# A change to a kernel

A Trainium2 kernel in Tile for eight cores. Each change is traced through the code before it is run; then its result is given, and at the end why.

## The inputs

From the reference program:

~~~python
kernel_name = 'mk_early_fusion_d1_tok_img768_r4_4321bd'
~~~

The reference program's inputs, by name, type and shape, before any split over the cores:

~~~text
x: bfloat16 [4, 3, 64, 64]
txt: bfloat16 [4, 128, 192]
L0_tok_conv_w: bfloat16 [192, 3, 4, 4]
L0_tok_conv_b: bfloat16 [192]
L0_tok_k_w: bfloat16 [96, 192]
L0_tok_k_b: bfloat16 [96]
L0_tok_v_w: bfloat16 [96, 192]
L0_tok_v_b: bfloat16 [96]
L0_tok_q_w: bfloat16 [96, 192]
L0_tok_q_b: bfloat16 [96]
L0_tok_proj_w: bfloat16 [192, 96]
L0_tok_proj_b: bfloat16 [192]
L0_attn_Wqkv: bfloat16 [192, 576]
L0_attn_bqkv: bfloat16 [576]
L0_attn_Wb1: bfloat16 [192, 128]
L0_attn_Wb2: bfloat16 [128, 60]
L0_attn_temperature: bfloat16 [1]
L0_attn_Wproj: bfloat16 [192, 192]
L0_attn_bproj: bfloat16 [192]
L0_attn_ln_w: bfloat16 [192]
L0_attn_ln_b: bfloat16 [192]
L0_attn_mn_w: bfloat16 [16]
L0_attn_mn_b: bfloat16 [16]
L0_ffn_router_w: bfloat16 [8, 192]
L0_ffn_w1: bfloat16 [8, 512, 192]
L0_ffn_w2: bfloat16 [8, 192, 512]
~~~

## The kernel

This version passes the check below.

~~~python
from contextlib import ExitStack
import ml_dtypes
import numpy as np
from concourse import bass, mybir
from concourse.kernels.custom_comms.operand import DstId, remote_transfer
from concourse.libnrt import (
    TRN2_NUM_CORES_PER_NODE,
    PhysicalAddress,
    get_dma_mask_from_physical,
    logical_to_physical_core_id,
)
F32 = mybir.dt.float32
BF = mybir.dt.bfloat16
ALU = mybir.AluOpType
ACT = mybir.ActivationFunctionType
AX = mybir.AxisListType
GROUP = [list(range(8))]
EPS = 1e-5
K16 = float(np.sqrt(16.0 * EPS))
KAP = float(np.float32(K16).astype(ml_dtypes.bfloat16))
def input_shard_spec():
    ab = ("core_a", "core_b")
    al = ("core_a", "core_b", "hbm")
    return {
        "x": (ab, None, None, None),
        "txt": (ab, None, None),
        "L0_ffn_w1": (al, None, None),
        "L0_ffn_w2": (al, None, None),
    }
SEND_ENGINES = 8
ARMS = 4
def _to_first(arm):
    node = arm.logical - arm.logical % TRN2_NUM_CORES_PER_NODE
    rel = arm.logical - node
    dst = logical_to_physical_core_id(rel - rel % 8, arm.node_id_4 & 1, trn_type="TRN2")
    free = get_dma_mask_from_physical(arm.pa.phys, dst)
    mine = [e for e in range(16) if free >> e & 1][-SEND_ENGINES:]
    assert len(mine) == SEND_ENGINES
    pa = PhysicalAddress.from_phys(dst)
    return rel % 8, DstId(rid=pa.rid, pnc=pa.pnc), sum(1 << e for e in mine)
def _tables():
    d = np.arange(192)
    blk = np.zeros((192, 12, 17), np.float32)
    blk[d, d // 16, :] = 1.0
    blk = blk.reshape(2, 96, 204).transpose(1, 0, 2).reshape(96, 408)
    m = np.arange(128)[:, None]
    n = np.arange(128)[None, :]
    neg = np.where(m <= n, 0.0, -1e30).astype(np.float32)
    msk = np.where(m <= n, 1.0, 0.0).astype(np.float32)
    p = np.arange(96)
    ev = ((p // 16) % 2 == 0).astype(np.float32)
    den = np.zeros((96, 12, 17), np.float32)
    floor = np.float32(1e-6 * KAP)
    den[0, :, 16] = floor.astype(ml_dtypes.bfloat16)
    den[1, :, 16] = floor - den[0, :, 16]
    low = np.concatenate([blk, ev[:, None], 1.0 - ev[:, None], den.reshape(96, 204)], axis=1)
    low = np.concatenate([low, np.zeros((32, 614), np.float32)], axis=0)
    return np.concatenate([low, np.tile(neg, 4), np.tile(msk, 4)], axis=1)
TOK = ((0, 128), (128, 64), (192, 128), (320, 64))
def kernel(tc, ins, outs):
    nc = tc.nc
    out = outs[0]
    I = {k[3:] if k.startswith("L0_") else k: v[tuple([slice(None)] * len(v.shape))] for k, v in ins.items()}
    cst_np = _tables()
    cst_d = nc.inline_tensor(cst_np.astype(ml_dtypes.bfloat16), name="cst_tab")
    sel_np = np.stack([np.zeros((96, 408), np.float32), cst_np[0:96, 0:408]])
    sel_d = nc.inline_tensor(sel_np.astype(ml_dtypes.bfloat16), name="sel_tab")
    pid = nc.partition_id()
    r = pid % 2
    spid = nc.sync.partition_id()
    nosync = mybir.DependencyInfo(mybir.DependencyClass.NoSync, mybir.DependencyReason.DATA)
    group = {"load": None, "done": []}
    def table(name):
        p = nc.scalar.preload_act_table_set(name)
        for d in group["done"]:
            tc.add_manual_dep(p.ins, d.ins.name, nosync, reason="act table")
        group["load"], group["done"] = p, []
    def act(*a, **k):
        i = nc.scalar.activation(*a, **k)
        tc.add_manual_dep(i.ins, group["load"].ins.name, nosync, reason="act table")
        group["done"].append(i)
        return i
    with (
        ExitStack() as stack,
        tc.sbuf_pool(name="w", bufs=1) as wp,
        tc.sbuf_pool(name="a", bufs=1) as ap,
        tc.psum_pool(name="ps", bufs=5) as pp,
        tc.psum_pool(name="pd", bufs=1) as pd,
        tc.psum_pool(name="pw", bufs=2) as pq2,
    ):
        def ps(name, pool=pp):
            t = pool.tile([128, 512], F32, name=name, tag="ps" if pool is pp else "pw")
            return t
        def psb(name, pool=pp):
            t = pool.tile([128, 1024], BF, name=name, tag="ps" if pool is pp else "pw")
            return t
        mm = nc.tensor.matmul
        V = nc.vector
        A = nc.scalar
        qw = wp.tile([96, 2, 192], BF, name="qw")
        pw = wp.tile([96, 2, 96], BF, name="pw")
        cw = wp.tile([96, 2, 3, 4, 4], BF, name="cw")
        vw = wp.tile([96, 192], BF, name="vw")
        xp = wp.tile([12, 16, 16, 4], BF, name="xp")
        brow = wp.tile([1, 384], BF, name="brow")
        cb = wp.tile([96, 2], BF, name="cb")
        vb = wp.tile([96, 1], BF, name="vb")
        tx = wp.tile([128, 2, 193], BF, name="tx")
        wq = wp.tile([96, 2, 576], BF, name="wq")
        w1n = wp.tile([128, 4, 192], BF, name="w1n")
        w2n = wp.tile([96, 2, 512], BF, name="w2n")
        lw = wp.tile([96, 2], BF, name="lw")
        lb = wp.tile([96, 2, 97], BF, name="lb")
        bq = wp.tile([1, 576], BF, name="bq")
        wb1 = wp.tile([96, 2, 128], BF, name="wb1")
        wb2 = wp.tile([128, 12, 5], BF, name="wb2")
        cst = wp.tile([128, 1638], BF, name="cst")
        mr = wp.tile([96, 408], BF, name="mr")
        tmp = wp.tile([128, 1], BF, name="tmp")
        wj = wp.tile([96, 2, 192], BF, name="wj")
        mw = wp.tile([96, 1], BF, name="mw")
        mb = wp.tile([96, 97], BF, name="mb")
        bj = wp.tile([1, 192], BF, name="bj")
        rw = wp.tile([8, 192], BF, name="rw")
        x = I["x"]
        def pc(src):
            return src.rearrange("(c p) -> p c", p=96)
        def pcd(src):
            return src.rearrange("(c p) d -> p c d", p=96)
        def xload(eng, c):
            eng.dma_start(
                out=xp[c * 4 : c * 4 + 4].rearrange("p g w s -> p g (w s)"),
                in_=x[0, c].rearrange("(g i) w -> i g w", i=4),
            )
        def rep6(src):
            return src.unsqueeze(0).unsqueeze(2).broadcast_to([6, 16, 1])
        ONE2 = 1.0019378662109375
        def ones(t):
            V.memset(t.bitcast(F32), ONE2)
        stack.enter_context(
            tc.manual_schedule(
                engines={mybir.EngineType.PE, mybir.EngineType.Activation, mybir.EngineType.DVE, mybir.EngineType.SP}
            )
        )
        OWN = (slice(0, 128), slice(128, 192))
        ROW = (slice(0, 128), slice(0, 64))
        table("exp_and_others")
        ident = wp.tile([128, 128], BF, name="ident")
        nc.gpsimd.memset(ident[:], 0.0)
        nc.gpsimd.affine_select(
            out=ident[:],
            in_=ident[:],
            compare_op=ALU.not_equal,
            fill=1.0,
            base=0,
            pattern=[[-1, 128]],
            channel_multiplier=1,
        )
        cwp = wp.tile([96, 2, 4, 32], BF, name="cwp")
        P = wp.tile([128, 256], BF, name="P")
        oh = wp.tile([1, 128], BF, name="oh")
        oh96 = wp.tile([1, 97], BF, name="oh96")
        cbp = wp.tile([96, 2, 128], BF, name="cbp")
        vbp = wp.tile([96, 128], BF, name="vbp")
        kc = wp.tile([128, 3], F32, name="kc")
        Wp = wp.tile([97, 2, 576], BF, name="Wp")
        wvr = wp.tile([97, 2, 192], F32, name="wvr")
        wt1 = wp.tile([96, 1024], BF, name="wt1")
        wt2 = wp.tile([128, 768], BF, name="wt2")
        wall1 = wp.tile([96, 8, 1024], BF, name="wall1")
        wall2 = wp.tile([128, 8, 768], BF, name="wall2")
        onef = wp.tile([1, 128], F32, name="onef")
        mv = ap.tile([128, 4, 2], F32, name="mv")
        Vv = ap.tile([128, 2, 193], BF, name="Vv")
        xnT = ap.tile([97, 2, 448], BF, name="xnT")
        gv = ap.tile([128, 2, 12, 17], BF, name="gv")
        gvo = ap.tile([128, 2, 12, 17], BF, name="gvo")
        oT = ap.tile([97, 2, 192], BF, name="oT")
        aT = ap.tile([128, 2, 320], BF, name="aT")
        us = ap.tile([128, 448], BF, name="us")
        kf = ap.tile([96, 2, 256], BF, name="kf")
        kn = ap.tile([128, 2, 192], BF, name="kn")
        kno = ap.tile([128, 192], BF, name="kno")
        h2 = ap.tile([128, 2, 192], F32, name="h2")
        dm = wp.tile([128, 256], BF, name="dm")
        V.memset(dm[:], 0.0)
        V.memset(aT[:, :, 256:320], 0.0)
        V.memset(cwp[:], 0.0)
        ones(P[:])
        V.memset(oh[:], 0.0)
        V.memset(oh[:, 12:13], 1.0)
        V.memset(oh96[:], 0.0)
        V.memset(oh96[:, 96:97], 1.0)
        V.memset(lb[:], 0.0)
        V.memset(mb[:], 0.0)
        V.memset(vbp[:], 0.0)
        V.memset(cbp[:], 0.0)
        V.memset(kc[:, 0:1], EPS)
        V.memset(kc[:, 1:2], EPS * EPS)
        V.memset(kc[:, 2:3], -1.0)
        V.memset(onef[:], 1.0)
        V.memset(tx[0:64, 0, 0:192], 0.0)
        V.memset(tx[0:64, 0, 192:193], 0.0)
        V.memset(tx[64:128, 0, 192:193], 1.0)
        V.memset(tx[64:128, 1, 0:192], 0.0)
        V.memset(Vv[:, :, 192:193], 1.0)
        V.memset(gv[:, :, :, 16], KAP)
        V.memset(gvo[:, :, :, 16], KAP)
        two = wp.tile([96, 128], BF, name="two")
        V.memset(two[:], 0.0)
        V.memset(two[0:2, :], 1.0)
        V.memset(wvr[96:97, 1, :], 0.0)
        dum = pd.tile([128, 512], F32, name="dum")
        def warm(n):
            for _ in range(n):
                mm(dum[:, 0:256], dm[:, 0:128], dm[:], start=True, stop=True)
        S, Q, G = nc.sync, nc.scalar, nc.gpsimd
        S.dma_start(out=qw[:, 0, :], in_=I["tok_q_w"][:, :])
        Q.dma_start(out=qw[:, 1, :], in_=I["tok_k_w"][:, :])
        S.dma_start(out=cw[:], in_=I["tok_conv_w"].rearrange("(c p) a i j -> p c a i j", p=96))
        xload(Q, 0)
        S.dma_start(out=brow[:, 0:96], in_=I["tok_q_b"].unsqueeze(0))
        Q.dma_start(out=brow[:, 96:192], in_=I["tok_k_b"].unsqueeze(0))
        xload(S, 1)
        xload(Q, 2)
        G.dma_start(out=cb[:], in_=pc(I["tok_conv_b"]))
        G.dma_start(out=pw[:], in_=pcd(I["tok_proj_w"]))
        G.dma_start(out=vw[:], in_=I["tok_v_w"][:, :])
        S.dma_start(out=brow[:, 192:384], in_=I["tok_proj_b"].unsqueeze(0))
        S.dma_start(out=vb[:], in_=pc(I["tok_v_b"]))
        S.dma_start(out=tx[0:64, 1, 0:192], in_=I["txt"][0, 64:128, :])
        S.dma_start(out=tx[64:128, 0, 0:192], in_=I["txt"][0, 0:64, :])
        S.dma_start(out=wq[:], in_=pcd(I["attn_Wqkv"]))
        S.dma_start(out=lb[:, :, 96], in_=pc(I["attn_ln_b"]))
        S.dma_start(out=lw[:], in_=pc(I["attn_ln_w"]))
        S.dma_start(out=bq[:], in_=I["attn_bqkv"].unsqueeze(0))
        G.dma_start(out=mr[:], in_=sel_d[bass.ds(r, 1), :, :].rearrange("o p f -> (o p) f"))
        S.dma_start(out=wj[:], in_=pcd(I["attn_Wproj"]))
        S.dma_start(out=mw[:], in_=rep6(I["attn_mn_w"]))
        S.dma_start(out=mb[:, 96:97], in_=rep6(I["attn_mn_b"]))
        S.dma_start(out=bj[:], in_=I["attn_bproj"].unsqueeze(0))
        S.dma_start(out=rw[:], in_=I["ffn_router_w"][:, :])
        S.dma_start(out=w1n[:], in_=I["ffn_w1"][0].rearrange("(p t) h -> p t h", t=4))
        S.dma_start(out=wb1[:], in_=pcd(I["attn_Wb1"]))
        S.dma_start(out=wb2[:], in_=I["attn_Wb2"].rearrange("p (h k) -> p h k", k=5))
        S.dma_start(out=tmp[:], in_=I["attn_temperature"].unsqueeze(0).broadcast_to([128, 1]))
        S.dma_start(out=cst[:], in_=cst_d[:, :])
        S.dma_start(out=w2n[:], in_=I["ffn_w2"][0].rearrange("(c p) i -> p c i", p=96))
        got = [nc.dram_tensor(f"got{t}", [8, 128 >> t, 192], BF) for t in range(2)]
        for t in range(2):
            S.dma_start(
                out=got[t].rearrange("r p d -> (r p) d").rearrange("(p a) d -> p a d", p=128),
                in_=dm[:, 0:192].unsqueeze(1).broadcast_to([128, 8 >> t, 192]),
            )
        pt = psb("pt")
        ptv = pt[0:96, 0:384].rearrange("p (a d) -> p a d", d=96)
        warm(10)
        for k in range(2):
            for c in range(2):
                nc.tensor.transpose(ptv[:, 2 * c + k, :], qw[:, k, c * 96 : c * 96 + 96], ident[0:96, 0:96])
        wT = wp.tile([96, 4, 96], BF, name="wT")
        V.tensor_copy(wT[:], ptv)
        V.tensor_copy(cwp[:, :, :, 0:12].rearrange("p c j a -> p c a j"), cw[:].rearrange("p c a i j -> p c (a i) j"))
        cwv = [cwp[:, c].rearrange("p j a -> p (j a)") for c in range(2)]
        V.tensor_copy(cbp[:, :, 12:13], cb[:].unsqueeze(2))
        pq = ps("pq")
        warm(4)
        for c in range(2):
            mm(pq[:, 0:192], cwv[c], wT[:, 2 * c : 2 * c + 2, :], start=c == 0, stop=False)
        for c in range(2):
            mm(pq[:, 0:192], cbp[:, c], wT[:, 2 * c : 2 * c + 2, :], start=False, stop=False)
        mm(pq[:, 0:192], oh[:], brow[:, 0:192], start=False, stop=True)
        pt2 = psb("pt2", pq2)
        for c in range(2):
            nc.tensor.transpose(pt2[0:96, c * 96 : c * 96 + 96], pw[:, c, :], ident[0:96, 0:96])
        wqk = wp.tile([128, 2, 192], BF, name="wqk")
        wvp = wp.tile([128, 192], BF, name="wvp")
        wTp = wp.tile([96, 192], BF, name="wTp")
        A.copy(wqk[:, 0, :], pq[:, 0:192])
        for j, eng in enumerate((V.tensor_copy, V.tensor_copy, A.copy, nc.gpsimd.tensor_copy)):
            eng(P[32 * j : 32 * j + 12, :].rearrange("p (g w) -> p g w", g=16), xp[:, :, :, j])
        V.tensor_copy(wTp[:], pt2[0:96, 0:192])
        V.tensor_tensor(out=wqk[:, 1, :], in0=pq[:, 0:192], in1=wqk[:, 0, :], op=ALU.subtract)
        V.tensor_copy(cwp[:, :, 0, 12:13], cb[:].unsqueeze(2))
        V.tensor_copy(vbp[:, 12:13], vb[:])
        pqk = [ps("pqq"), ps("pqk")]
        for s in range(2):
            for k in range(2):
                mm(pqk[k][0:96, 0:256], wqk[:, s, k * 96 : k * 96 + 96], P[:], start=s == 0, stop=s == 1)
        pv = ps("pv", pq2)
        for c in range(2):
            mm(pv[0:96, c * 192 : c * 192 + 192], vw[:, c * 96 : c * 96 + 96], wTp[:], start=True, stop=True)
        warm(3)
        qT = ap.tile([96, 256], F32, name="qT")
        kT = ap.tile([96, 256], F32, name="kT")
        sc = float(1.0 / np.sqrt(96.0))
        A.activation(qT[:], pqk[0][0:96, 0:256], ACT.Copy, scale=sc)
        V.tensor_copy(kT[:], pqk[1][0:96, 0:256])
        vpt = wp.tile([96, 2, 192], BF, name="vpt")
        A.copy(vpt[:], pv[0:96, 0:384].rearrange("p (c d) -> p c d", c=2))
        st = ap.tile([128, 4, 6], F32, name="st")
        S2 = ap.tile([128, 4], F32, name="S2")
        V.memset(S2[:, 3:4], 1.0)
        V.bn_stats(out=st[:, 3, :], in_=tx[:, 1, 0:192])
        V.bn_aggr(out=mv[:, 3, :], in_=st[:, 3, :])
        nmx = ap.tile([128, 2], F32, name="nmx")
        Pm = ap.tile([128, 2, 256], BF, name="Pm")
        for i in range(2):
            sv = ps(f"s{i}")[:, 0:256]
            mm(sv, qT[:, i * 128 : i * 128 + 128], kT[:], start=True, stop=True)
            V.tensor_reduce(nmx[:, i : i + 1], sv, axis=AX.X, op=ALU.max, negate=True)
            act(Pm[:, i, :], sv, ACT.Exp, bias=nmx[:, i : i + 1])
        pvp = ps("pvp", pq2)
        for c in range(2):
            mm(pvp[:, 0:192], cwv[c], vpt[:, c, :], start=c == 0, stop=False)
        mm(pvp[:, 0:192], vbp[:], wTp[:], start=False, stop=False)
        mm(pvp[:, 0:192], oh[:], brow[:, 192:384], start=False, stop=True)
        V.tensor_copy(wvp[:], pvp[:, 0:192])
        pas = [psb("pa0"), psb("pa1")]
        def paT(i):
            for m in range(2):
                nc.tensor.transpose(pas[i][:, m * 128 : m * 128 + 128], Pm[:, i, m * 128 : m * 128 + 128], ident[:])
            V.tensor_copy(
                aT[:, :, i * 128 : i * 128 + 128], pas[i][:, 0:256].rearrange("p (m n) -> p m n", m=2)
            )
        def bqrow(p, lo, w):
            for c in range(2):
                mm(p[0:97, 0:w], lb[:, c, :], wq[:, c, lo : lo + w], start=c == 0, stop=False)
            mm(p[0:97, 0:w], oh96[:], bq[:, lo : lo + w], start=False, stop=True)
        paT(0)
        pvv = ps("pvv")
        pbv = ps("pbv")
        for m in range(2):
            mm(pvv[:, m * 192 : m * 192 + 192], P[:, m * 128 : m * 128 + 128], wvp[:], start=True, stop=True)
        paT(1)
        warm(3)
        A.copy(Vv[:, :, 0:192], pvv[:, 0:384].rearrange("p (m d) -> p m d", m=2))
        table("abs_reciprocal_sqrt_and_small")
        uab = [ps("ua"), ps("ub")]
        u = [uab[i // 2][:, 256 * (i % 2) : 256 * (i % 2) + 193] for i in range(3)]
        mm(u[2], ident[:], tx[:, 0, :], start=True, stop=False, skip_group_check=True)
        for i in range(3):
            n0 = TOK[i][0]
            for m in range(2):
                mm(
                    u[i],
                    aT[:, m, n0 : n0 + 128],
                    Vv[:, m, :],
                    start=m == 0 and i < 2,
                    stop=m == 1,
                    skip_group_check=True,
                )
        bqrow(pbv, 384, 192)
        wjp = wp.tile([97, 2, 192], BF, name="wjp")
        rT = wp.tile([96, 2, 8], BF, name="rT")
        pbj = ps("pbj", pq2)
        for c in range(2):
            mm(pbj[0:97, 0:192], mb[:], wj[:, c, :], start=c == 0, stop=False)
        mm(pbj[0:97, 0:192], oh96[:], bj[:], start=False, stop=True)
        for c in range(2):
            mm(pbj[0:96, 192 + c * 8 : 200 + c * 8], rw[:, c * 96 : c * 96 + 96], ident[0:8, 0:8], start=True, stop=True)
        pbk = ps("pbk")
        bqrow(pbk, 0, 384)
        A.activation(wvr[96:97, 0, :], pbv[96:97, 0:192], ACT.Copy, scale=0.5 * KAP / K16)
        def spread(src, dst):
            with tc.collective(replica_groups=GROUP, shared_outs=[dst[:]], sems=1) as cc:
                inc = cc.remote_dma_broadcast_einops(dst[:], src[:], remote_sem=cc.sems[0], repeat="R p f -> S p R f")
                cc.wait_inc(cc.sems[0], inc, acquire=[dst[:]])
        pw1 = psb("pw1", pq2)
        for c in range(2):
            for t in range(4):
                nc.tensor.transpose(
                    pw1[0:96, c * 512 + t * 128 : c * 512 + t * 128 + 128], w1n[:, t, c * 96 : c * 96 + 96], ident[:]
                )
        warm(4)
        lwf = wp.tile([96, 2, 2], F32, name="lwf")
        def onesp(t):
            return nc.gpsimd.memset(t.bitcast(F32), ONE2)
        nc.gpsimd.memset(Wp[96:97, 1, 0:384], 1.0)
        for c in range(2):
            onesp(xnT[96:97, c, 0:384])
        nc.gpsimd.memset(xnT[:, :, 384:448], 0.0)
        nc.gpsimd.memset(us[:, 384:448], 0.0)
        nc.gpsimd.memset(kf[:, :, 192:256], 0.0)
        identf = wp.tile([128, 128], F32, name="identf")
        nc.gpsimd.tensor_copy(identf[:], ident[:])
        nc.gpsimd.memset(kn[64:128, 1, :], 0.0)
        nc.gpsimd.memset(h2[64:128, 1, :], 0.0)
        onesp(oT[96:97, :, :].rearrange("p c n -> p (c n)"))
        nc.gpsimd.tensor_copy(lwf[:, 0, :], lw[:])
        nc.gpsimd.tensor_scalar(lwf[:, 1, :], lw[:], 0.5 * KAP / K16, None, op0=ALU.mult)
        for c in range(2):
            nc.gpsimd.tensor_scalar(wvr[0:96, c, :], wq[:, c, 384:576], lwf[:, 1, c : c + 1], None, op0=ALU.mult)
        for c in range(2):
            nc.gpsimd.tensor_scalar(Wp[0:96, c, 0:384], wq[:, c, 0:384], lwf[:, 0, c : c + 1], None, op0=ALU.mult)
        wm = wp.tile([97, 2, 12], F32, name="wm")
        wh = wp.tile([97, 2, 12, 8], F32, name="wh")
        wv = wvr[:].rearrange("p c (h e) -> p c h e", e=16)
        nc.gpsimd.tensor_tensor(out=wh[:], in0=wv[:, :, :, 0:8], in1=wv[:, :, :, 8:16], op=ALU.add)
        for k in (4, 2):
            nc.gpsimd.tensor_tensor(out=wh[:, :, :, 0:k], in0=wh[:, :, :, 0:k], in1=wh[:, :, :, k : 2 * k], op=ALU.add)
        nc.gpsimd.tensor_tensor(out=wm[:], in0=wh[:, :, :, 0], in1=wh[:, :, :, 1], op=ALU.add)
        nc.gpsimd.tensor_scalar(wm[:], wm[:], -1.0 / 16.0, None, op0=ALU.mult)
        for c in range(2):
            last = nc.gpsimd.tensor_tensor(
                out=Wp[:, c, 384:576].rearrange("p (h e) -> p h e", e=16),
                in0=wm[:, c].unsqueeze(2).broadcast_to([97, 12, 16]),
                in1=wv[:, c],
                op=ALU.add,
            )
        def later(i, j=None):
            tc.add_manual_dep(i.ins, (j or last).ins.name, nosync, reason="pool order")
        neg = cst[:, 614:1126].rearrange("p (a n) -> p a n", a=4)
        msk = cst[:, 1126:1638].rearrange("p (a n) -> p a n", a=4)
        vr = ap.tile([128, 2, 4], F32, name="vr")
        rd = ap.tile([128, 2, 4], F32, name="rd")
        nb = ap.tile([128, 4], F32, name="nb")
        rs = ap.tile([128, 4], F32, name="rs")
        x1 = ap.tile([128, 4, 192], BF, name="x1")
        xn = ap.tile([128, 4, 192], BF, name="xn")
        def squares(b):
            n = 2 - b
            A.activation(
                S2[:, 2 * b : 2 * b + n],
                uab[b][:, :].rearrange("p (i f) -> p i f", f=256)[:, 0:n, 192],
                ACT.Square,
            )
        for i in (0, 1, 2):
            V.bn_stats(out=st[:, i, :], in_=u[i][:, 0:192])
            if i == 1:
                squares(0)
        squares(1)
        A.copy(wjp[96:97, 0, :], pbj[96:97, 0:192])
        A.copy(rT[:], pbj[0:96, 192:208].rearrange("p (c e) -> p c e", c=2))
        act(rs[:], S2[:], ACT.Abs_reciprocal_sqrt)
        for i in (0, 1, 2):
            V.bn_aggr(out=mv[:, i, :], in_=st[:, i, :])
        V.scalar_tensor_tensor(out=vr[:, 0, :], in0=S2[:], scalar=EPS, in1=mv[:, :, 1], op0=ALU.mult, op1=ALU.add)
        V.scalar_tensor_tensor(out=vr[:, 1, :], in0=vr[:, 0, :], scalar=EPS, in1=mv[:, :, 1], op0=ALU.mult, op1=ALU.add)
        act(rd[:], vr[:], ACT.Abs_reciprocal_sqrt)
        V.scalar_tensor_tensor(out=nb[:], in0=mv[:, :, 0], scalar=-1.0, in1=rd[:, 0, :], op0=ALU.mult, op1=ALU.mult)
        for i in (3, 2):
            src = u[i][:, 0:192] if i == 2 else tx[:, 1, 0:192]
            A.activation(x1[:, i, :], src, ACT.Identity, scale=rd[:, 0, i : i + 1], bias=nb[:, i : i + 1])
        gg = ap.tile([128, 4], F32, name="gg")
        V.tensor_tensor(out=gg[:], in0=rd[:, 1, :], in1=vr[:, 0, :], op=ALU.mult)
        for i in (1, 0):
            if i == 0:
                V.tensor_tensor(out=gg[:], in0=gg[:], in1=rd[:, 0, :], op=ALU.mult)
            V.tensor_scalar(
                x1[:, i, :], u[i][:, 0:192], mv[:, i, 0:1], rd[:, 0, i : i + 1], op0=ALU.subtract, op1=ALU.mult
            )
        for i in (1, 3, 0, 2):
            V.tensor_scalar(xn[:, i, :], x1[:, i, :], gg[:, i : i + 1], None, op0=ALU.mult)
        table("exp_and_others")
        x1T = ap.tile([96, 2, 384], BF, name="x1T")
        px = [psb("px"), psb("px")]
        def pxT(k, src, i):
            for c in range(2):
                n0 = c * 384 + TOK[i][0]
                nc.tensor.transpose(px[k][0:96, n0 : n0 + 128], src[:, i, c * 96 : c * 96 + 96], ident[:])
        for i in (1, 3, 0, 2):
            pxT(0, x1, i)
        for i in (1, 3, 0, 2):
            pxT(1, xn, i)
        warm(3)
        w2p = wp.tile([128, 4, 12], BF, name="w2p")
        for k, (s_, f_) in enumerate(((0, 0.25), (2, 0.25), (1, 0.5), (3, 0.5))):
            wlast = nc.gpsimd.tensor_scalar(w2p[:, k, :], wb2[:, :, s_], f_, None, op0=ALU.mult)
            later(wlast)
        tcl = wp.tile([128, 1], F32, name="tcl")
        later(nc.gpsimd.tensor_scalar(tcl[:], tmp[:], 0.1, 2.0, op0=ALU.max, op1=ALU.min), wlast)
        nc.gpsimd.tensor_scalar(tcl[:], tcl[:], 0.5, None, op0=ALU.mult)
        mskf = wp.tile([96, 2], F32, name="mskf")
        later(nc.gpsimd.tensor_copy(mskf[:], cst[0:96, 408:410]), wlast)
        for c in range(2):
            V.tensor_copy(x1T[:, c, :], px[0][0:96, c * 384 : c * 384 + 384])
        pss = ps("pss")
        for c in range(2):
            mm(pss[:, 0:384], wb1[:, c, :], x1T[:, c, :], start=c == 0, stop=c == 1)
        h = ap.tile([128, 4, 192], F32, name="h")
        def resid(b):
            V.tensor_tensor(
                out=h[:, 2 * b : 2 * b + 2, :],
                in0=uab[b][:, :].rearrange("p (i f) -> p i f", f=256)[:, :, 0:192],
                in1=rs[:, 2 * b : 2 * b + 2].unsqueeze(2).broadcast_to([128, 2, 192]),
                op=ALU.mult,
            )
        A.copy(Wp[96:97, 0, 0:384], pbk[96:97, 0:384])
        A.activation(h[:, 2, :], u[2][:, 0:192], ACT.Copy, scale=rs[:, 2:3])
        later(nc.gpsimd.tensor_copy(h[:, 3, :], tx[:, 1, 0:192]), wlast)
        th = ap.tile([128, 384], BF, name="th")
        act(th[:], pss[:, 0:384], ACT.Tanh, scale=0.5)
        V.tensor_copy(xnT[0:96, :, 0:384], px[1][0:96, 0:768].rearrange("p (c n) -> p c n", c=2))
        V.tensor_copy(wt1[:], pw1[0:96, 0:1024])
        spread(wt1, wall1)
        V.scalar_tensor_tensor(out=us[:, 0:384], in0=th[:], scalar=1.0, in1=pss[:, 0:384], op0=ALU.add, op1=ALU.mult)
        own = xnT[:, :, bass.ds(r * 192, 192)]
        qf = ap.tile([96, 2, 192], BF, name="qf")
        qp = ap.tile([96, 2, 2, 192], BF, name="qp")
        T = ap.tile([128, 4, 4, 12], F32, name="T")
        du = ap.tile([128, 4, 12], F32, name="du")
        def elu1(out_, src, shape, name):
            e = ap.tile(shape, BF, name=name)
            act(e[:], src, ACT.Exp, bias=kc[0 : shape[0], 2:3])
            V.scalar_tensor_tensor(out=out_, in0=e[:], scalar=1.0, in1=src, op0=ALU.min, op1=ALU.max)
        def qk(f, base):
            pk = ps("pk")
            for co in range(2):
                for ci in range(2):
                    mm(
                        pk[0:96, co * 192 : co * 192 + 192],
                        Wp[:, ci, base + co * 96 : base + co * 96 + 96],
                        own[:, ci, :],
                        start=ci == 0,
                        stop=ci == 1,
                    )
            return pk[0:96, 0:384].rearrange("p (c n) -> p c n", c=2)
        pkq = qk(qf, 0)
        elu1(qf[:], pkq, [96, 2, 192], "eq")
        pkk = qk(kf, 192)
        def tok(dst, src, lo):
            for c in range(2):
                mm(dst, src(c), Wp[:, c, lo : lo + 192], start=c == 0, stop=c == 1)
        pk01 = ps("pk01")
        for i in range(2):
            tok(pk01[:, i * 192 : i * 192 + 192], lambda c: xnT[:, c, i * 128 : i * 128 + 128], 192)
        warm(2)
        ppm = ps("ppm")
        for i in range(4):
            mm(ppm[:, i * 48 : i * 48 + 48], us[:, TOK[i][0] : TOK[i][0] + 128], w2p[:], start=True, stop=True)
        elu1(kf[:, :, 0:192], pkk, [96, 2, 192], "ek")
        for s in range(2):
            V.tensor_scalar(qp[:, :, s, :], qf[:], mskf[:, s : s + 1], None, op0=ALU.mult)
        en = ap.tile([128, 2, 192], BF, name="en")
        act(en[:], pk01[:, 0:384].rearrange("p (i n) -> p i n", i=2), ACT.Exp, bias=kc[:, 2:3])
        act(T[:], ppm[:, 0:192].rearrange("p (i k h) -> p i k h", i=4, k=4), ACT.Tanh)
        table("silu_and_others")
        am = ap.tile([128, 4, 12], F32, name="am")
        a0 = ap.tile([128, 4, 12], F32, name="a0")
        AT = [ap.tile([128, 3, 4, 128 >> t], BF, name=f"AT{t}") for t in range(2)]
        pcs = {}
        def negs(t, g):
            w = 128 >> t
            pcs[t, g] = ps("pc", pq2 if t == 1 else pp)
            mm(pcs[t, g][:, 0 : 4 * w], ident[:], neg[:, :, 0:w], start=True, stop=False, skip_group_check=True)
        def scores(t, g):
            w = 128 >> t
            masked = (t, g) in pcs
            if not masked:
                pcs[t, g] = ps("pc")
            for c in range(2):
                mm(
                    pcs[t, g][:, c * 2 * w : (c + 1) * 2 * w],
                    kf[32 * g : 32 * g + 32, c, t * 128 : t * 128 + 128],
                    qp[32 * g : 32 * g + 32, c, :, t * 128 : t * 128 + w],
                    start=not masked,
                    stop=not masked or c == 1,
                    skip_group_check=True,
                )
        def score(t, g, eng):
            w = 128 >> t
            src = pcs[t, g][:, 0 : 4 * w].rearrange("p (a n) -> p a n", a=4)
            if eng == "A":
                A.activation(AT[t][:, g], src, ACT.Relu)
            else:
                V.tensor_tensor(out=AT[t][:, g], in0=src, in1=msk[:, :, 0:w], op=ALU.mult)
        for t, g in ((0, 1), (0, 2), (1, 1), (1, 2)):
            negs(t, g)
        pkt = psb("pkt")
        for c in range(2):
            nc.tensor.transpose(pkt[:, c * 96 : c * 96 + 96], kf[:, c, 0:128], ident[0:96, 0:96])
        V.tensor_tensor(out=du[:], in0=T[:, :, 2, :], in1=T[:, :, 3, :], op=ALU.subtract)
        V.tensor_scalar(a0[:], T[:, :, 0, :], 1.0, None, op0=ALU.add)
        V.scalar_tensor_tensor(out=am[:], in0=T[:, :, 1, :], scalar=1.0, in1=a0[:], op0=ALU.add, op1=ALU.mult)
        for i in range(2):
            w = TOK[i][1]
            V.scalar_tensor_tensor(
                out=kn[0:w, i, :], in0=en[0:w, i, :], scalar=1.0, in1=pk01[0:w, i * 192 : i * 192 + 192], op0=ALU.min, op1=ALU.max
            )
        V.tensor_copy(kno[:], pkt[:, 0:192])
        warm(1)
        for t, g in ((0, 1), (0, 2), (1, 1), (1, 2), (0, 0), (1, 0)):
            scores(t, g)
        pv01, pvo = ps("pv01"), ps("pvo")
        for i in range(2):
            tok(pv01[:, i * 192 : i * 192 + 192], lambda c: xnT[:, c, i * 128 : i * 128 + 128], 384)
        warm(2)
        for i in range(2):
            tok(pvo[:, i * 192 : i * 192 + 192], lambda c: xnT[:, c, bass.ds(r * 192 + i * 128, 128)], 384)
        yy = ap.tile([128, 4, 12], F32, name="yy")
        act(yy[:], du[:], ACT.Sin, scale=1.5707963)
        y2 = ap.tile([128, 4, 12], F32, name="y2")
        V.tensor_tensor(out=y2[:], in0=yy[:], in1=yy[:], op=ALU.mult)
        zz = ap.tile([128, 4, 12], F32, name="zz")
        V.scalar_tensor_tensor(out=zz[:], in0=y2[:], scalar=-0.5, in1=am[:], op0=ALU.add, op1=ALU.mult)
        score(0, 1, "A")
        score(0, 0, "V")
        t1 = ap.tile([128, 4, 12], F32, name="t1")
        act(t1[:], zz[:], ACT.Tanh, scale=-0.5)
        t2 = ap.tile([128, 4, 12], F32, name="t2")
        act(t2[:], t1[:], ACT.Tanh, scale=tcl[:, 0:1])
        pw2 = psb("pw2")
        w2v = w2n[:].rearrange("p c (i t) -> p c t i", t=4)
        for t in range(4):
            for c in range(2):
                nc.tensor.transpose(pw2[:, t * 192 + c * 96 : t * 192 + c * 96 + 96], w2v[:, c, t, :], ident[0:96, 0:96])
        gvf = gv[:].rearrange("p i h e -> p i (h e)")
        gof = gvo[:].rearrange("p i h e -> p i (h e)")
        def gated(dst, gate, src):
            V.scalar_tensor_tensor(
                out=dst[:].rearrange("p i h e -> p (i h) e")[:, :, 0:16],
                in0=gate.rearrange("p i h -> p (i h)").unsqueeze(2).broadcast_to([128, 24, 16]),
                scalar=3.0,
                in1=src[:, 0:384].rearrange("p (a e) -> p a e", e=16),
                op0=ALU.add,
                op1=ALU.mult,
            )
        gated(gv, t2[:, 0:2], pv01)
        gated(gvo, t2[:, bass.ds(r * 2, 2)], pvo)
        score(1, 0, "V")
        for t, g in ((0, 2), (1, 1), (1, 2)):
            score(t, g, "A")
        b0 = ap.tile([96, 2, 204], BF, name="b0")
        b1 = ap.tile([96, 2, 204], BF, name="b1")
        pst = ps("pst", pq2)
        for c in range(2):
            for i in range(2):
                mm(pst[0:96, c * 204 : c * 204 + 204], kn[:, i, c * 96 : c * 96 + 96], gvf[:, i, :], start=i == 0, stop=i == 1)
        V.tensor_tensor(out=b0[:].rearrange("p c f -> p (c f)"), in0=pst[0:96, 0:408], in1=mr[:], op=ALU.mult)
        po = [ps("po0"), ps("po1")]
        for t in range(2):
            mm(po[t][0 : 128 >> t, 0:204], two[:, 0 : 128 >> t], cst[0:96, 410:614], start=True, stop=False, skip_group_check=True)
        pst1 = ps("pst1")
        for c in range(2):
            mm(
                pst1[0:96, c * 204 : c * 204 + 204],
                kno[:, c * 96 : c * 96 + 96],
                gof[:, 0, :],
                start=True,
                stop=True,
            )
        resid(0)
        V.tensor_tensor(out=b1[:].rearrange("p c f -> p (c f)"), in0=pst1[0:96, 0:408], in1=cst[0:96, 0:408], op=ALU.mult)
        ho = ap.tile([128, 2, 192], F32, name="ho")
        nc.gpsimd.tensor_copy(ho[:], h[:, bass.ds(r * 2, 2), :])
        for t in range(2):
            for g in range(3):
                for q_ in range(4):
                    hd = (q_ // 2) * 6 + 2 * g + q_ % 2
                    mm(
                        po[t][0 : 128 >> t, hd * 17 : hd * 17 + 17],
                        AT[t][:, g, q_, :],
                        gof[:, t, hd * 17 : hd * 17 + 17],
                        start=False,
                        stop=False,
                        skip_group_check=True,
                    )
            bs = [b0] if t == 0 else [b0, b1]
            for b in bs:
                for c in range(2):
                    mm(
                        po[t][0 : 128 >> t, 0:204],
                        qf[:, c, OWN[t]],
                        b[:, c, :],
                        start=False,
                        stop=b is bs[-1] and c == 1,
                        skip_group_check=True,
                    )
        table("abs_reciprocal_sqrt_and_small")
        mwf = wp.tile([96, 1], F32, name="mwf")
        tc.add_manual_dep(nc.gpsimd.tensor_copy(mwf[:], mw[:]).ins, wlast.ins.name, nosync, reason="pool order")
        nc.gpsimd.tensor_scalar(wjp[0:96], wj[:], mwf[:, 0:1], None, op0=ALU.mult)
        y = ap.tile([128, 2, 192], BF, name="y")
        yT = ap.tile([96, 2, 256], BF, name="yT")
        o = ap.tile([128, 2, 192], BF, name="o")
        pov = [po[t][0 : 128 >> t, 0:204].rearrange("p (h e) -> p h e", e=17) for t in range(2)]
        sq = ap.tile([128, 2, 12, 17], F32, name="sq")
        sn = ap.tile([128, 2, 12], F32, name="sn")
        rr = ap.tile([128, 2, 12], F32, name="rr")
        for t in range(2):
            A.activation(sq[ROW[t], t], pov[t], ACT.Square)
            V.tensor_reduce(sn[ROW[t], t], sq[ROW[t], t], axis=AX.X, op=ALU.add)
            act(rr[ROW[t], t], sn[ROW[t], t], ACT.Abs_reciprocal_sqrt, scale=1.0 / 16.0)
            V.tensor_tensor(
                out=o[ROW[t], t, :].rearrange("p (h e) -> p h e", e=16),
                in0=pov[t][:, :, 0:16],
                in1=rr[ROW[t], t].unsqueeze(2).broadcast_to([128 >> t, 12, 16]),
                op=ALU.mult,
            )
        ph = [ps("ph0"), ps("ph1", pq2)]
        def base(t):
            w = 128 >> t
            mm(ph[t][0:w, 0:192], identf[:, 0:w], ho[:, t, :], start=True, stop=False, skip_group_check=True)
        for t in range(2):
            base(t)
        pot = [psb("pot0"), psb("pot1")]
        V.tensor_copy(wt2[:], pw2[:, 0:768])
        spread(wt2, wall2)
        mv2 = ap.tile([128, 2, 2], F32, name="mv2")
        st2 = ap.tile([128, 2, 6], F32, name="st2")
        r2 = ap.tile([128, 2], F32, name="r2")
        for t in range(2):
            w = 128 >> t
            for c in range(2):
                nc.tensor.transpose(pot[t][0:96, c * w : c * w + w], o[0:w, t, c * 96 : c * 96 + 96], ident[0:w, 0:w])
            A.copy(oT[0:96, :, OWN[t]], pot[t][0:96, 0 : 256 >> t].rearrange("p (c n) -> p c n", c=2))
            warm(4 - t)
            for c in range(2):
                k = 97 if c == 0 else 96
                mm(
                    ph[t][ROW[t], 0:192],
                    oT[0:k, c, OWN[t]],
                    wjp[0:k, c, :],
                    start=False,
                    stop=c == 1,
                    skip_group_check=True,
                )
        warm(4)
        for t in range(2):
            V.bn_stats(out=st2[ROW[t], t, :], in_=ph[t][ROW[t], 0:192])
        for t in range(2):
            V.bn_aggr(out=mv2[ROW[t], t, :], in_=st2[ROW[t], t, :])
            act(r2[ROW[t], t : t + 1], mv2[ROW[t], t, 1:2], ACT.Abs_reciprocal_sqrt, bias=kc[ROW[t], 0:1])
        table("silu_and_others")
        warm(5)
        pyt = [psb("pyt0", pq2), psb("pyt1")]
        for t in range(2):
            w = 128 >> t
            V.tensor_scalar(
                y[0:w, t, :], ph[t][0:w, 0:192], mv2[0:w, t, 0:1], r2[0:w, t : t + 1], op0=ALU.subtract, op1=ALU.mult
            )
            for c in range(2):
                nc.tensor.transpose(pyt[t][0:96, c * w : c * w + w], y[0:w, t, c * 96 : c * 96 + 96], ident[0:w, 0:w])
        V.tensor_copy(yT[:, :, 0:128], pyt[0][0:96, 0:256].rearrange("p (c n) -> p c n", c=2))
        V.tensor_copy(
            yT[:, :, 128:256].rearrange("p c (a n) -> p c a n", a=2),
            pyt[1][0:96, 0:128].rearrange("p (c n) -> p c n", c=2).unsqueeze(2).broadcast_to([96, 2, 2, 64]),
        )
        for t in range(2):
            A.copy(h2[ROW[t], t, :], ph[t][ROW[t], 0:192])
        warm(3)
        pr = ps("pr", pq2)
        for t in range(2):
            for c in range(2):
                mm(pr[:, t * 8 : t * 8 + 8], yT[:, c, t * 128 : t * 128 + 128], rT[:, c, :], start=c == 0, stop=c == 1)
        hTs = {}
        def up(e):
            hT = ap.tile([128, 4, 192], BF, name="hT", bufs=8)
            for k in range(2):
                pe = ps("pe")
                for j in range(2):
                    it = 2 * k + j
                    for c in range(2):
                        mm(
                            pe[:, j * 192 : j * 192 + 192],
                            wall1[:, e, c * 512 + it * 128 : c * 512 + it * 128 + 128],
                            yT[:, c, 0:192],
                            start=c == 0,
                            stop=c == 1,
                        )
                act(hT[:, 2 * k : 2 * k + 2, :], pe[:, 0:384].rearrange("p (j n) -> p j n", j=2), ACT.Silu)
            hTs[e] = hT
        m8 = ap.tile([128, 2, 8], F32, name="m8")
        zt = ap.tile([128, 2, 8], F32, name="zt")
        dz = ap.tile([128, 2, 8], F32, name="dz")
        ee = ap.tile([128, 2, 8], F32, name="ee")
        se = ap.tile([128, 2], F32, name="se")
        es = ap.tile([128, 2, 8], F32, name="es")
        prv = pr[:, 0:16].rearrange("p (t e) -> p t e", t=2)
        for t in range(2):
            V.max(out=m8[:, t, :], in_=pr[:, t * 8 : t * 8 + 8])
        V.tensor_tensor(out=zt[:], in0=prv, in1=m8[:, :, 0:1].broadcast_to([128, 2, 8]), op=ALU.subtract)
        act(zt[:], zt[:], ACT.Tanh, scale=0.5)
        V.tensor_scalar(dz[:], zt[:], -1.0, 1.0, op0=ALU.mult, op1=ALU.add)
        V.reciprocal(dz[:], dz[:])
        V.scalar_tensor_tensor(out=ee[:], in0=zt[:], scalar=1.0, in1=dz[:], op0=ALU.add, op1=ALU.mult)
        V.tensor_reduce(se[:], ee[:], axis=AX.X, op=ALU.add)
        rz = ap.tile([128, 2], F32, name="rz")
        V.reciprocal(rz[:], se[:])
        for t in range(2):
            V.scalar_tensor_tensor(
                out=es[:, t, :],
                in0=pr[:, t * 8 : t * 8 + 8],
                scalar=m8[:, t, 1:2],
                in1=ee[:, t, :],
                op0=ALU.is_ge,
                op1=ALU.mult,
            )
        up(0)
        up(1)
        up(2)
        pim = ps("pim", pq2)
        for t in range(2):
            mm(pim[0:1, 0:8], rz[ROW[t], t : t + 1], ee[ROW[t], t, :], start=t == 0, stop=t == 1)
        im = ap.tile([1, 8], F32, name="im")
        V.tensor_copy(im[:], pim[0:1, 0:8])
        iall = ap.tile([1, 8, 8], F32, name="iall")
        with tc.collective(replica_groups=GROUP, shared_outs=[iall[:]], sems=1) as cc:
            inc = cc.remote_dma_broadcast_einops(iall[:], im[:], remote_sem=cc.sems[0], repeat="R p f -> S p R f")
            cc.wait_inc(cc.sems[0], inc, acquire=[iall[:]])
        up(3)
        up(4)
        pib = ps("pib", pq2)
        mm(pib[:, 0:64], onef[:], iall[:].rearrange("p r e -> p (r e)"), start=True, stop=True)
        bal = ap.tile([128, 8], F32, name="bal")
        V.tensor_reduce(bal[:], pib[:, 0:64].rearrange("p (r e) -> p e r", r=8), axis=AX.X, op=ALU.add)
        V.tensor_scalar(bal[:], bal[:], 0.1, 0.91, op0=ALU.mult, op1=ALU.add)
        rb = ap.tile([128, 8], F32, name="rb")
        V.reciprocal(rb[:], bal[:])
        gw = ap.tile([128, 2, 8], F32, name="gw")
        dn = ap.tile([128, 2], F32, name="dn")
        V.tensor_tensor(out=gw[:], in0=es[:], in1=rb[:].unsqueeze(1).broadcast_to([128, 2, 8]), op=ALU.mult)
        V.tensor_reduce(dn[:], gw[:], axis=AX.X, op=ALU.add)
        rdn = ap.tile([128, 2], F32, name="rdn")
        V.reciprocal(rdn[:], dn[:])
        for t in range(2):
            V.tensor_scalar(gw[:, t, :], gw[:, t, :], rdn[:, t : t + 1], None, op0=ALU.mult)
        gp = ap.tile([128, 4], F32, name="gp")
        for k in range(2):
            V.tensor_copy(
                gp[64 * k : 64 * k + 64, :],
                gw[64 * k : 64 * k + 64, 1, :].rearrange("p (a k) -> p a k", k=2)[:, :, k],
            )
        mine = [ap.tile([128 >> t, 192], BF, name=f"mine{t}") for t in range(2)]
        acc = [h2[:, 0, :], None]
        def part(name="acc", p=128):
            return ap.tile([p, 192], F32, name=name, bufs=5 if name == "accb" else 4)[:]
        def down(e):
            hT = hTs[e]
            pf = ps("pf", pp if e in (5, 7) else pq2)
            for it in range(4):
                mm(
                    pf[:, 0:192],
                    hT[:, it, 0:128],
                    wall2[:, e, it * 192 : it * 192 + 192],
                    start=it == 0,
                    stop=it == 3,
                )
            nxt = part()
            if e == 1:
                V.tensor_scalar(nxt, pf[:, 0:192], gw[:, 0, e : e + 1], None, op0=ALU.mult)
            else:
                V.scalar_tensor_tensor(
                    out=nxt, in0=pf[:, 0:192], scalar=gw[:, 0, e : e + 1], in1=acc[e % 2], op0=ALU.mult, op1=ALU.add
                )
            acc[e % 2] = nxt
            if e == 7:
                nc.gpsimd.tensor_tensor(out=mine[0][:], in0=acc[0], in1=acc[1], op=ALU.add)
        def pair(k):
            pf = ps("pf", pp if k % 2 else pq2)
            for it in range(4):
                for j in range(2):
                    e = 2 * k + j
                    mm(
                        pf[64 * j : 64 * j + 64, 0:192],
                        hTs[e][:, it, 128:192],
                        wall2[:, e, it * 192 : it * 192 + 192],
                        start=it == 0,
                        stop=it == 3,
                        skip_group_check=True,
                    )
            nxt = part("accb")
            if k == 1:
                V.tensor_scalar(nxt, pf[:, 0:192], gp[:, k : k + 1], None, op0=ALU.mult)
            else:
                V.scalar_tensor_tensor(
                    out=nxt, in0=pf[:, 0:192], scalar=gp[:, k : k + 1], in1=accb[k % 2], op0=ALU.mult, op1=ALU.add
                )
            accb[k % 2] = nxt
            if k == 3:
                both, half = part("accb"), part("accu", 64)
                V.tensor_tensor(out=both, in0=accb[0], in1=accb[1], op=ALU.add)
                V.tensor_copy(half, both[64:128])
                V.tensor_tensor(out=mine[1][:], in0=both[0:64], in1=half, op=ALU.add)
        accb = [h2[:, 1, :], None]
        ov = out.rearrange("b (r n) d -> (b r) n d", r=2)
        with tc.collective(replica_groups=GROUP, shared_outs=[g[:, :, :] for g in got], sems=2) as cc:
            for t in range(2):
                if t == 0:
                    for e in range(8):
                        if 0 < e < 4:
                            up(e + 4)
                        down(e)
                else:
                    for k in range(4):
                        pair(k)
                for arm in tc.SwitchCoreId([mybir.EngineType.Pool], n=TRN2_NUM_CORES_PER_NODE * ARMS):
                    rank, to, engines = _to_first(arm)
                    if rank:
                        cc.remote_dma_fused(
                            [
                                remote_transfer(
                                    dst_ids=[to],
                                    dma_engine_mask=engines,
                                    remote_sem=cc.sems[t].sem,
                                    src=mine[t][:],
                                    dst=got[t][rank],
                                )
                            ]
                        )
                    else:
                        cc.wait_entry_barrier(synchronizes=[got[t][:, :, :]])
                        cc.wait_inc(cc.sems[t], 7 * SEND_ENGINES, acquire=[got[t][:, :, :]])
                Q.dma_start(out=ov[0, OWN[t]], in_=mine[t][:])
                with tc.If(spid == 0):
                    for a in range(2 - t):
                        S.dma_start(
                            out=ov[1:8, 128 * t + 64 * a : 128 * t + 64 * a + 64],
                            in_=got[t][1:8, 64 * a : 64 * a + 64, :],
                        )
~~~

## The check

Each version is built for the chip and then run in the instruction-level simulator with its race detector on. The run must end, and the outputs must be finite and agree with the reference within bounds. A version can fail by a data race, a semaphore race, a deadlock, NaN or inf, wrong values, a read of memory that it has not written, or a refusal by the build. The simulator fills memory that was never written with NaN and refuses most reads of bytes that still belong to an earlier tile. Tile gives a tile its slot at its first write; tiles of one tag take their slots in the order in which the code first writes them, while other ready work may be reordered; a deadlock over slots is found when the kernel is built.

## Change 1, to the kernel above

~~~diff
--- before.py
+++ after.py
@@ -479,13 +479,8 @@
         for c in range(2):
             mm(pss[:, 0:384], wb1[:, c, :], x1T[:, c, :], start=c == 0, stop=c == 1)
         h = ap.tile([128, 4, 192], F32, name="h")
-        def resid(b):
-            V.tensor_tensor(
-                out=h[:, 2 * b : 2 * b + 2, :],
-                in0=uab[b][:, :].rearrange("p (i f) -> p i f", f=256)[:, :, 0:192],
-                in1=rs[:, 2 * b : 2 * b + 2].unsqueeze(2).broadcast_to([128, 2, 192]),
-                op=ALU.mult,
-            )
+        def resid(i):
+            V.tensor_scalar(h[:, i, :], u[i][:, 0:192], rs[:, i : i + 1], None, op0=ALU.mult)
         A.copy(Wp[96:97, 0, 0:384], pbk[96:97, 0:384])
         A.activation(h[:, 2, :], u[2][:, 0:192], ACT.Copy, scale=rs[:, 2:3])
         later(nc.gpsimd.tensor_copy(h[:, 3, :], tx[:, 1, 0:192]), wlast)
@@ -494,6 +489,7 @@
         V.tensor_copy(xnT[0:96, :, 0:384], px[1][0:96, 0:768].rearrange("p (c n) -> p c n", c=2))
         V.tensor_copy(wt1[:], pw1[0:96, 0:1024])
         spread(wt1, wall1)
+        resid(0)
         V.scalar_tensor_tensor(out=us[:, 0:384], in0=th[:], scalar=1.0, in1=pss[:, 0:384], op0=ALU.add, op1=ALU.mult)
         own = xnT[:, :, bass.ds(r * 192, 192)]
         qf = ap.tile([96, 2, 192], BF, name="qf")
@@ -540,9 +536,10 @@
         a0 = ap.tile([128, 4, 12], F32, name="a0")
         AT = [ap.tile([128, 3, 4, 128 >> t], BF, name=f"AT{t}") for t in range(2)]
         pcs = {}
+        pcb = ps("pcb", pq2)
         def negs(t, g):
             w = 128 >> t
-            pcs[t, g] = ps("pc", pq2 if t == 1 else pp)
+            pcs[t, g] = pcb[:, (g - 1) * 256 : g * 256] if t == 1 else ps("pc")
             mm(pcs[t, g][:, 0 : 4 * w], ident[:], neg[:, :, 0:w], start=True, stop=False, skip_group_check=True)
         def scores(t, g):
             w = 128 >> t
@@ -579,13 +576,16 @@
                 out=kn[0:w, i, :], in0=en[0:w, i, :], scalar=1.0, in1=pk01[0:w, i * 192 : i * 192 + 192], op0=ALU.min, op1=ALU.max
             )
         V.tensor_copy(kno[:], pkt[:, 0:192])
-        warm(1)
+        pw2 = psb("pw2", pq2)
+        w2v = w2n[:].rearrange("p c (i t) -> p c t i", t=4)
+        for t in range(4):
+            for c in range(2):
+                nc.tensor.transpose(pw2[:, t * 192 + c * 96 : t * 192 + c * 96 + 96], w2v[:, c, t, :], ident[0:96, 0:96])
         for t, g in ((0, 1), (0, 2), (1, 1), (1, 2), (0, 0), (1, 0)):
             scores(t, g)
         pv01, pvo = ps("pv01"), ps("pvo")
         for i in range(2):
             tok(pv01[:, i * 192 : i * 192 + 192], lambda c: xnT[:, c, i * 128 : i * 128 + 128], 384)
-        warm(2)
         for i in range(2):
             tok(pvo[:, i * 192 : i * 192 + 192], lambda c: xnT[:, c, bass.ds(r * 192 + i * 128, 128)], 384)
         yy = ap.tile([128, 4, 12], F32, name="yy")
@@ -596,15 +596,12 @@
         V.scalar_tensor_tensor(out=zz[:], in0=y2[:], scalar=-0.5, in1=am[:], op0=ALU.add, op1=ALU.mult)
         score(0, 1, "A")
         score(0, 0, "V")
+        resid(1)
         t1 = ap.tile([128, 4, 12], F32, name="t1")
         act(t1[:], zz[:], ACT.Tanh, scale=-0.5)
         t2 = ap.tile([128, 4, 12], F32, name="t2")
         act(t2[:], t1[:], ACT.Tanh, scale=tcl[:, 0:1])
-        pw2 = psb("pw2")
-        w2v = w2n[:].rearrange("p c (i t) -> p c t i", t=4)
-        for t in range(4):
-            for c in range(2):
-                nc.tensor.transpose(pw2[:, t * 192 + c * 96 : t * 192 + c * 96 + 96], w2v[:, c, t, :], ident[0:96, 0:96])
+        warm(3)
         gvf = gv[:].rearrange("p i h e -> p i (h e)")
         gof = gvo[:].rearrange("p i h e -> p i (h e)")
         def gated(dst, gate, src):
@@ -619,11 +616,11 @@
         gated(gv, t2[:, 0:2], pv01)
         gated(gvo, t2[:, bass.ds(r * 2, 2)], pvo)
         score(1, 0, "V")
-        for t, g in ((0, 2), (1, 1), (1, 2)):
-            score(t, g, "A")
+        score(0, 2, "A")
+        A.activation(AT[1][:, 1:3], pcb[:].rearrange("p (g a n) -> p g a n", g=2, a=4), ACT.Relu)
         b0 = ap.tile([96, 2, 204], BF, name="b0")
         b1 = ap.tile([96, 2, 204], BF, name="b1")
-        pst = ps("pst", pq2)
+        pst = ps("pst")
         for c in range(2):
             for i in range(2):
                 mm(pst[0:96, c * 204 : c * 204 + 204], kn[:, i, c * 96 : c * 96 + 96], gvf[:, i, :], start=i == 0, stop=i == 1)
@@ -640,7 +637,6 @@
                 start=True,
                 stop=True,
             )
-        resid(0)
         V.tensor_tensor(out=b1[:].rearrange("p c f -> p (c f)"), in0=pst1[0:96, 0:408], in1=cst[0:96, 0:408], op=ALU.mult)
         ho = ap.tile([128, 2, 192], F32, name="ho")
         nc.gpsimd.tensor_copy(ho[:], h[:, bass.ds(r * 2, 2), :])
@@ -705,7 +701,9 @@
             for c in range(2):
                 nc.tensor.transpose(pot[t][0:96, c * w : c * w + w], o[0:w, t, c * 96 : c * 96 + 96], ident[0:w, 0:w])
             A.copy(oT[0:96, :, OWN[t]], pot[t][0:96, 0 : 256 >> t].rearrange("p (c n) -> p c n", c=2))
-            warm(4 - t)
+            if t == 0:
+                warm(3)
+        for t in range(2):
             for c in range(2):
                 k = 97 if c == 0 else 96
                 mm(
@@ -716,10 +714,8 @@
                     stop=c == 1,
                     skip_group_check=True,
                 )
-        warm(4)
-        for t in range(2):
+            warm(3)
             V.bn_stats(out=st2[ROW[t], t, :], in_=ph[t][ROW[t], 0:192])
-        for t in range(2):
             V.bn_aggr(out=mv2[ROW[t], t, :], in_=st2[ROW[t], t, :])
             act(r2[ROW[t], t : t + 1], mv2[ROW[t], t, 1:2], ACT.Abs_reciprocal_sqrt, bias=kc[ROW[t], 0:1])
         table("silu_and_others")
~~~

### Trace

1. The diff, in order.
 - `resid(b)`, a two-token-tile multiply over `uab[b]`, becomes `resid(i)`, a `V.tensor_scalar` of `u[i][:, 0:192]` by `rs[:, i:i+1]` into `h[:, i, :]`.
 - `resid(0)` now follows `spread(wt1, wall1)`.
 - New tile `pcb` (tag "pw", 2 slots). `negs(1,1)` and `negs(1,2)` write its columns 0:256 and 256:512; each previously had its own bank.
 - `pw2` moves from tag "ps" to "pw", and its eight transposes move before `scores`. `warm(1)` and `warm(2)` go.
 - `resid(1)` follows `score(0, 0, "V")`; `warm(3)` is added.
 - `score(1,1,"A")` and `score(1,2,"A")` become one Relu over `pcb` into `AT[1][:, 1:3]`.
 - `pst` moves from "pw" to "ps"; the late `resid(0)` goes.
 - The projection loop is split, with the `ph` matmuls and `bn_stats`/`bn_aggr`/`act` in a second loop; warm counts change.

2. Does `h` still get all its bytes? `resid(0)` writes `h[:, 0]`, `resid(1)` writes `h[:, 1]`, `A.activation(h[:, 2, :], ...)` and the pool copy write 2 and 3. `ho` reads `h[:, bass.ds(r * 2, 2), :]` after all four in program order. `u[i]` is a PSUM view read as one tensor input; `rs` is a [128,1] fp32 SBUF scalar, legal on VectorE. `rs` was written by `act(rs[:], S2[:], ...)` well before. Complete.

3. Can the "ps" tag (5 slots) deadlock?
 - First writes run `ub, ua, pbv, pbk, px, px, pss, pk, pk, pk01, ppm, pc01, pc02, pkt, pc00, pc10, pv01, pvo, pst, po0, po1, pst1, ph0, pot0, pot1`.
 - At `ppm` the holders are `ua`, both `pk`, `pk01`, `ppm`. `elu1` frees the two `pk` banks for `pc01` and `pc02`; `act(T)` frees `ppm` for `pkt`.
 - `pc00` and `pc10` take the banks of `pk01` (freed by `kn`) and `pkt` (freed by `kno`), both VectorE work that needs no later matmul.
 - `pv01` waits on `score(0,1,"A")`, and `pvo` on `score(0,0,"V")` or `resid(1)`; none of these reads `pv01`.
 - `pst` takes the remaining free bank, at latest after `resid(1)`. `po0`, `po1`, `pst1` follow `gated`, `score(1,0)` and `score(0,2)`, all earlier in their engines' order. `ph0` takes the spare, and the `pot` tiles take those of `pst` and `pst1`.
 No cycle appears.

4. And the "pw" tag (2 slots)? The sequence is `pbj, pw1, pcb, pw2, ph1, pyt0, pr`. `pcb` takes `pbj`'s slot after the `wjp` and `rT` copies. `pw2` takes `pw1`'s after `V.tensor_copy(wt1[:], ...)`. `ph1` takes `pcb`'s after the joint Relu. `pyt0` takes `pw2`'s after `wt2` is copied, which needs only the transposes. `pr` follows the `yT` reads of `pyt0`. This closes.

5. Are the shapes of the joint Relu right? `pcb[:]` is [128, 512] rearranged to (g=2, a=4, n=64): 2·4·64 = 512. `AT[1]` is [128, 3, 4, 64], and `[:, 1:3]` gives [128, 2, 4, 64]. For g=1 the data lies in columns 0:256 and lands in `AT[1][:, 1]`; for g=2, columns 256:512 land in index 2. `AT[1][:, 0]` still comes from `score(1, 0, "V")`. The indices agree, and all 512 columns are written.

6. Do the two open groups in `pcb` disturb each other? The write is `mm(pcs[t, g][:, 0 : 4 * w], ident[:], neg[:, :, 0:w], start=True, stop=False, skip_group_check=True)`. [128, 512] fp32 is 2 KiB per partition, exactly one bank, and 128 output partitions cover all four quadrants. The loop runs (0,1), (0,2), (1,1), (1,2) on TensorE in program order:
 - (0,1) and (0,2): each has its own "ps" bank.
 - (1,1): first_mm clears the whole `pcb` bank, writes -1e30 or 0 into columns 0:256 and sets their bits. The group stays open.
 - (1,2): first_mm clears the bits of the whole bank again, columns 0:256 included, then writes and sets 256:512.
 The Trainium skill's PSUM page states that a first_mm clears the bits over the whole 2 KiB bank for the quadrants written, and that a second one makes an open group's next matmul without it overwrite its partial sum, with no error raised.

7. Following it to `scores`: `masked` is true for (1,1), so `start=not masked` is False. With w=64, c=0 addresses columns 0:128 and c=1 columns 128:256. All those bits are clear, so both matmuls overwrite. The mask values are gone, and columns 0:256 hold raw scores. For (1,2) the bits of 256:512 are set: scores add to the mask as intended. The intervening `pw2` transposes go to another bank and do not set bits here. `skip_group_check=True` leaves the group check aside.

8. What reaches the output? The Relu on `AT[1][:, 1]` was to zero the future entries through -1e30. Now the entries with m > n, m < 64, keep their relu'd values. Features from `elu1` are max(src, min(exp(src−1), 1)), positive, and `qp` is `qf` times a 0/1 mask, so the products are not zero. Four heads (q_ = 0..3 with g=1: heads 2, 3, 8, 9) attend to later keys for own tokens 128..191. `po[1]` accumulates these finite values; the normalisation by `rr` keeps a changed direction. The result passes through `wjp` into `ph[1]`, then router and experts. Everything is finite.

9. Is the split projection loop sound? `base(1)` opens `ph1` and `base(0)` opens `ph0`, in different banks, so their first_mm flags do not meet. `oT[0:96, :, OWN[t]]` is written by `A.copy` for both t before the second loop. `pot0` and `pot1` are separate tiles. `bn_stats` reads `ph[t]` after its own `stop`. `warm` writes only `dum`. Nothing is lost.

10. Weighing: slots, shapes and `h` hold. The certain fault on every schedule is the second `start=True` in `pcb`, which turns the masked accumulation of (1,1) into an overwrite. No NaN, race or refusal precedes it. The forecast is finite but wrong values; the remaining doubt is only whether the disturbance of four heads over 64 tokens exceeds the bounds.

Verdict before the run: it gives wrong values (chance of passing: 7 in 100).

### Result

The version failed with a data race.

~~~text
concourse.bass_interp.WorkerRaceCondition: Worker process crashed during simulation: 1 (exit code 1), 2 (exit code 1), 3 (exit code 1), 4 (exit code 1), 5 (exit code 1), 6 (exit code 1), 7 (exit code 1), 8 (exit code 1)
Worker 1 raised bass_rust.PsumBankConflict: PSUM bank conflict (core 0): PE WRITE(pcb_531) and the earlier PE WRITE(pcb_531) both use PSUM bank 7, partitions 0-31, and nothing orders them: the earlier instruction is PE instruction #274 and engine PE is only synchronized with PE instructions through #234. PSUM collision: two Tensor Engine matmuls from different row tiles (stationary operands at SBUF partitions 32 and 64, tiling mode 32x128) write the same PSUM bank quadrant (partitions 0-127 and 0-127) without ordering. The PE array runs different row tiles of one tiling mode concurrently; on t [cut]
Prior Instruction I-561 :  PE Matmult out=[dt.float32@pcb_531_set+128:[[512, 128], [1, 128]]] in=[dt.bfloat16@qp_490_set+25088:[[768, 32], [192, 2], [1, 64]], dt.bfloat16@kf_173_set+16768:[[512, 32], [1, 128]]] start_tensor_calc=False stop_tensor_calc=True tile_size=(32, 128) tile_position=(32, 0) ldweights=False  layer=timed_kernel
Current Instruction I-562 :  PE Matmult out=[dt.float32@pcb_531_set+256:[[512, 128], [1, 128]]] in=[dt.bfloat16@qp_490_set+49280:[[768, 32], [192, 2], [1, 64]], dt.bfloat16@kf_173_set+32896:[[512, 32], [1, 128]]] start_tensor_calc=False stop_tensor_calc=False tile_size=(32, 128) tile_position=(64, 0) ldweights=False  layer=timed_kernel
Prior Instruction Traceback:
File "kernel.py", line 585, in kernel
scores(t, g)
File "kernel.py", line 550, in scores
mm(
~~~

## Trying a fix

The message names two writes of `pcb_531` in bank 7. I-561 is `scores(1, 1)` with c=1, column 128, operands at partition 32. I-562 is `scores(1, 2)` with c=0, column 256, operands at partition 64. Both use tiling mode 32x128, and their operands start at different partitions, so they are different row tiles of one tiling mode; queue order alone does not order them, and PE was synchronized only through #234, before #274. The message is cut after that. The new `pcb` line and the `negs` line that slices it set this off. The second `start=True` in that bank also clears the mask bits of group (1, 1). One repair is one bank per row tile. Putting only (1, 2) in "ps" leaves "pw" room for the early `pw2`; the joint Relu must become two again.

~~~diff
--- before.py
+++ after.py
@@ -537,8 +537,7 @@
         AT = [ap.tile([128, 3, 4, 128 >> t], BF, name=f"AT{t}") for t in range(2)]
         pcs = {}
-        pcb = ps("pcb", pq2)
         def negs(t, g):
             w = 128 >> t
-            pcs[t, g] = pcb[:, (g - 1) * 256 : g * 256] if t == 1 else ps("pc")
+            pcs[t, g] = ps("pc", pq2 if (t, g) == (1, 1) else pp)
             mm(pcs[t, g][:, 0 : 4 * w], ident[:], neg[:, :, 0:w], start=True, stop=False, skip_group_check=True)
         def scores(t, g):
@@ -617,6 +616,6 @@
         gated(gvo, t2[:, bass.ds(r * 2, 2)], pvo)
         score(1, 0, "V")
-        score(0, 2, "A")
-        A.activation(AT[1][:, 1:3], pcb[:].rearrange("p (g a n) -> p g a n", g=2, a=4), ACT.Relu)
+        for t, g in ((0, 2), (1, 1), (1, 2)):
+            score(t, g, "A")
         b0 = ap.tile([96, 2, 204], BF, name="b0")
         b1 = ap.tile([96, 2, 204], BF, name="b1")
~~~

Every score group now has its own tile, and two live tiles never share a bank, so neither row tiles nor first_mm flags meet. The new risk is the five "ps" slots while `ua` lives until `resid(1)`. `pkt` can follow `kn`, `pc00` follows `kno`, `pc10` follows `score(0, 1)`, `pv01` follows `score(0, 0)` and `pvo` follows `resid(1)`; none waits on later TensorE work. "pw" runs `pc11`, `pw2`, `ph1` and closes. A hidden second fault is the smaller doubt. Chance of passing: 88 in 100.

The patched version passed the check.

The pass confirms that with (1, 1) and (1, 2) in separate banks the race is gone and the outputs stay within bounds; the extra tile in "ps" brings no deadlock. The patched version was not run on a chip. The patch cures the fault without adding order. A bank per row tile was one repair of the race; an order between the writes of the two row tiles would have been another. It gives up the shared bank and the joint Relu, and keeps the early `pw2`, the two `resid` calls and the split projection loop, none of which was tested alone.

## Why change 1 failed

The deciding rule is in the message and on the Trainium skill's PSUM page: different row tiles may not write one PSUM bank at the same time, and software must order them. Disjoint columns do not help, and Tile gives two TensorE writes queue order only.

Before the change, `ps("pc", pq2 if t == 1 else pp)` gave each of the two groups its own tile and so its own bank.

A chip can fail here too: the skill page records error 1004 for such writes at four or more fp32 columns per matmul; here each writes 128.

The trace in hindsight. Step 6 is true in what it says of the bits, but it stopped short. It asked "Do the two open groups in `pcb` disturb each other?" and tested only the has_written bits. Step 7 then followed the `scores` matmuls into the same bank and never looked at where their operands start. The printed `kf[32 * g : 32 * g + 32, c, ...]` shows the row tiles.

The bit argument of steps 6 to 8 still follows from the PSUM page: the second `start=True` clears the bits of columns 0:256, so (1, 1) would lose its mask. No run showed those wrong values, since the race stopped the simulator first. The patched version has neither fault.

Step 10's "No NaN, race or refusal precedes it" is false, and so is its claim that the only remaining doubt was the size of the disturbance.

To carry over. When a change packs several matmul outputs into one PSUM bank, check the start partitions of the stationary operands as well as the accumulate flags: in one tiling mode, sub-128-row operands at different start partitions are different row tiles, and queue order does not keep their writes to one bank and 32-partition quadrant apart.
